# Convolutional attention, multi-head attention and top-2 expert feed-forward with normalisations

A Trainium2 kernel in raw Bass, and a series of changes to it. Each change is traced through the code, then its result is given.

The kernel runs as one Block of five engine queues: sync issues loads and the stores, and the tensor, vector, scalar and GpSimd queues compute, ordered across engines only by semaphores. PSUM is a single tensor of eight banks, addressed as `bank(n)` or in pairs as `slot(n)`. A banded convolutional attention over 16 tiles comes first, then `fold_products` multiplies value and output weights into `fold`, and a layer norm produces `xn`. The second attention follows the list `JOBS`: projections, scores and three extra jobs rotate through four PSUM slots, where `slot_free` waits for the earlier reader of a slot and `job_ps` announces each finished job. A second layer norm, softmax routing to two experts, a split-precision feed-forward and a third layer norm finish the work.

## The inputs

The reference program's inputs, by name, type and shape:

~~~text
x: float32 [2, 128, 32, 32]
L0_conv_wq: float32 [128, 128]
L0_conv_bq: float32 [128]
L0_conv_wk: float32 [128, 128]
L0_conv_bk: float32 [128]
L0_conv_wv: float32 [128, 128]
L0_conv_bv: float32 [128]
L0_conv_gamma: float32 [128]
L0_conv_beta: float32 [128]
L1_attn_Wqkv: float32 [128, 3072]
L1_attn_bqkv: float32 [3072]
L1_attn_W0: float32 [1024, 128]
L1_attn_b0: float32 [128]
L1_ffn_Wr: float32 [128, 8]
L1_ffn_br: float32 [8]
L1_ffn_W1: float32 [8, 128, 256]
L1_ffn_b1: float32 [8, 256]
L1_ffn_W2: float32 [8, 256, 128]
L1_ffn_b2: float32 [8, 128]
L1_ffn_gamma: float32 [128]
L1_ffn_beta: float32 [128]
~~~

## The kernel

This version passes the check below. Parts that the changes do not touch are left out, as marked.

~~~python
from contextlib import ExitStack
import concourse.bass as bass
from concourse import mybir
F32 = mybir.dt.float32
BF16 = mybir.dt.bfloat16
F32R = mybir.dt.float32r
U32 = mybir.dt.uint32
ALU = mybir.AluOpType
ACT = mybir.ActivationFunctionType
AX_X = mybir.AxisListType.X
P = 128
NEG = -1.0e30
BIG = 3.0e38
BAND_KEYS = 362
def build(nc, t):
    x_in, out = t["x"], t["out"]
    B, C, H, W = x_in.shape
    HW = H * W
    N = B * HW
    assert C == P and W == 32 and B == 2
    GN_SIZE = C // 32
    BAND = BAND_KEYS
    KEYS = 3 * P
    BLOCKS = HW // P
    RUN = 16
    LINES = HW // RUN
    SHEARED = HW + RUN * RUN
    BUFS = 4
    D = C
    HEADS = t["L1_attn_Wqkv"].shape[1] // (3 * D)
    GROUP_AT = [0]
    for r in range(3):
        GROUP_AT.append(GROUP_AT[-1] + (HW - r + 2) // 3)
    SCORE_SCALE = float(D) ** -0.5
    TILES = HW // P
    PER_IMAGE = TILES
    E = t["L1_ffn_Wr"].shape[1]
    FF = t["L1_ffn_W1"].shape[2]
    FC = FF // P
    TOPK = 2
    CAPACITY = float(-(-N * 1.25 // E))
# ... lines 42 to 50 left out
    def groups(section, image):
        first_row = (2 * section + image) * HW
        return [(GROUP_AT[r], GROUP_AT[r + 1], (first_row + r) % 3, (first_row + r) // 3) for r in range(3)]
    ctx = ExitStack()
    with ctx:
        def sb(name, shape, dt=F32):
            return ctx.enter_context(nc.sbuf_tensor(name, shape, dt))
        def sem(name):
            return ctx.enter_context(nc.semaphore(name))
        ps = ctx.enter_context(nc.psum_tensor("ps", [P, 8 * 512], F32))
        def bank(n, lo=0, hi=512, rows=P):
            return ps[0:rows, n * 512 + lo:n * 512 + hi]
        def slot(n, lo=0, hi=1024):
            return ps[:, n * 1024 + lo:n * 1024 + hi]
        ident = sb("ident", [P, P])
        ident_b = sb("ident_b", [P, P], BF16)
        ones = sb("ones", [P, P])
        mean_w = sb("mean_w", [P, P])
        group_w = sb("group_w", [P, P])
        apart_w = sb("apart_w", [P, P])
        head_sel = sb("head_sel", [9 * HEADS, HEADS, P], BF16)
        x = sb("x", [P, N])
        conv_wT = sb("conv_wT", [P, 3, C])
        conv_ws = sb("conv_ws", [P, 2, 3, C])
        conv_b = sb("conv_b", [P, 3, 2])
        NVEC = 8
        NROWS = NVEC + E * FC + E
        NCOLS = NROWS + 3 * HEADS
        cols = sb("cols", [P, NCOLS])
        VEC = {n: cols[:, i:i + 1] for i, n in enumerate(
# ... lines 81 to 94 left out
        with ExitStack() as conv_only:
            conv_k_hi, conv_k_lo = (
                conv_only.enter_context(nc.sbuf_tensor(n, [P, 2, HW], F32R)) for n in ("conv_k_hi", "conv_k_lo"))
# ... lines 98 to 104 left out
        ROWS = N // P
# ... lines 106 to 112 left out
        with ExitStack() as early:
            probs = early.enter_context(nc.sbuf_tensor("probs", [P, BUFS, KEYS], F32))
            probsT = early.enter_context(nc.sbuf_tensor("probsT", [P, BUFS, KEYS], F32))
            conv_q_hi = early.enter_context(nc.sbuf_tensor("conv_q_hi", [P, N], F32R))
            conv_q_lo = early.enter_context(nc.sbuf_tensor("conv_q_lo", [P, N], F32R))
        with ExitStack() as middle:
            kT_hi, kT_lo, qT_hi, qT_lo = (
                middle.enter_context(nc.sbuf_tensor(n, [P, 2, HW], F32R)) for n in ("kT_hi", "kT_lo", "qT_hi", "qT_lo"))
        with ExitStack() as values_phase:
            t1, _, xs = (values_phase.enter_context(nc.sbuf_tensor(n, shape, F32)) for n, shape in (
# ... lines 123 to 132 left out
        with ExitStack() as key_input:
            xk = key_input.enter_context(nc.sbuf_tensor("xk", [P, 2, HW], F32))
        fold = sb("fold", [P, HEADS, 3, D])
        with ExitStack() as conv_mask:
            band = conv_mask.enter_context(nc.sbuf_tensor("band_sb", [P, PER_IMAGE, BAND], BF16))
            wvT = conv_mask.enter_context(nc.sbuf_tensor("wvT", [P, HEADS, 3, C], F32))
# ... lines 139 to 154 left out
        FOLD_BANKS = 3 * HEADS // 4
        FOLD_AT = (6, 7, 1, 2, 6, 7)
        VB_BANK = 0
# ... lines 158 to 165 left out
        b2s = sb("b2s", [P, 2, TOPK])
        hid = conv_o[:, :].rearrange("p (n f c) -> p n f c", n=2, f=FC)
        tokens_out = xv[:, :, :].rearrange("p b n -> p (b n)")
        xq_in, xk_in = ([sem(f"{n}_landed{b}") for b in range(2)] for n in ("xq", "xk"))
        x_in_sem = sem("x_landed")
        mask_in = sem("mask_landed")
        conv_w_in, cols_in, wqkv_in, wvT_in, w0_in, ffn_in = (sem(n) for n in (
            "conv_w_landed", "cols_landed", "wqkv_landed", "wvT_landed", "w0_landed", "ffn_landed"))
        out_sem = sem("out_stored")
        consts, ident_made = sem("consts"), sem("ident_made")
        pool_step, dve_step = sem("pool_step"), sem("dve_step")
        gn_stats, gn_apart, gn_square, gn_var, gn_root, gn_rstd = (sem(n) for n in (
            "gn_stats", "gn_apart", "gn_square", "gn_var", "gn_root", "gn_rstd"))
        ws_ready = [sem(f"ws_ready{b}") for b in range(2)]
        cb_ps, cb_sb = (sem(n) for n in ("cb_ps", "cb_sb"))
        k_ps, k_sb, k_lo_sb, q_ps, q_sb, q_lo_sb, v_ps, v_sb = (sem(n) for n in (
            "k_ps", "k_sb", "k_lo_sb", "q_ps", "q_sb", "q_lo_sb", "v_ps", "v_sb"))
        zeroed, folded = sem("zeroed"), sem("folded")
        cs_ps, cg_sb, cm_sb, ce_sb, cr_sb, cn_sb, ct_ps, ct_sb, co_ps, cx_sb = (
# ... lines 185 to 190 left out
        def ln_sems(k):
            return {n: sem(f"ln{k}_{n}") for n in (
                "mean", "centred", "square", "var", "sqrt", "rstd", "spread", "out")}
        LN = [ln_sems(k) for k in range(3)]
# ... lines 195 to 207 left out
        LN_PARTS = [((0, 1), (2, 3)), ((0, 1), (2, 3)), ((0, 1, 2), (3,))]
        CONV_TILES = N // P
        LAG_T, LAG_V = 2, 3
        CONV_STEPS = CONV_TILES + LAG_V
        CHUNKS = HW // 512
        def score_bank(n):
            return n % 3
        def out_bank(n):
            return 3 + n % 3
        def conv_at(step, lag):
            return step - lag if 0 <= step - lag < CONV_TILES else None
        def of_chunk(c):
            return c // CHUNKS, c % CHUNKS * 512
        def shift_at(b, j):
            return bank((j - 1) % 3, 0, 1) if b == 0 else bank(4, j, j + 1)
        FIRST_JOBS = (("k", 0), ("q", 0), ("k", 1))
        STEP_JOB = {0: ("v", 0), 1: ("q", 1), 2: ("v", 1), 4: ("k", 2), 5: ("q", 2), 6: ("k", 3), 7: ("v", 2),
                    9: ("q", 3), 10: ("v", 3)}
        STEP_OF = {job: s for s, job in STEP_JOB.items()}
        JOB_BANK = dict(zip(FIRST_JOBS, (6, 7, 5))) | {job: 6 + n % 2 for n, job in enumerate(STEP_JOB.values())}
        PREVIOUS_IN_BANK = dict(zip(STEP_JOB.values(), FIRST_JOBS[:2] + tuple(STEP_JOB.values())))
        def sheared(b, i):
            start = conv_e[:, b, i * P:i * P + P]
            return bass.AP(tensor=start.tensor, offset=start.offset,
                           ap=[list(start.ap[0]), [RUN, P // RUN], [RUN + 1, RUN]])
        THIRDS = ((0, 22, 0), (22, 43, 2), (43, 64, 1))
        UNITS = 2 * HEADS
        SLOTS = 4
        def unit(u):
            return u // HEADS, u % HEADS
        def unit_jobs(u):
            jobs = []
            for n in range(TILES):
                if n == 1 and u + 1 < UNITS:
                    jobs += [("keys", u + 1, 0), ("queries", u + 1, 0)]
                for kind, at in EXTRA_AT.items():
                    if at == (u, n):
                        jobs.append((kind, 0, 0))
                jobs.append(("score", u, n))
            return jobs
        EXTRA_AT = {"spread": (0, 4), "biases": (1, 4), "turned": (HEADS + 1, 4)}
        JOBS = [("queries", 0, 0), ("keys", 0, 0)] + [job for u in range(UNITS) for job in unit_jobs(u)]
        JOB_AT = {job: g for g, job in enumerate(JOBS)}
        def job_slot(job):
            return JOB_AT[job] % SLOTS
        SUMS_SLOT = (3, 2)
        block = ctx.enter_context(nc.Block())
        @block.sync
        def _(sp):
            for b in range(2):
                sp.dma_start(xq[:, b * HW:(b + 1) * HW], t["x_queries"][:, b, :]).then_inc(xq_in[b], 16)
                sp.dma_start(xk[:, b, :], t["x_keys"][:, b, :]).then_inc(xk_in[b], 16)
            sp.wait_ge(xq_in[1], 16)
            sp.dma_start(wqkv[:, :, :, :], t["qkv_weights"]).then_inc(wqkv_in, 16)
            sp.dma_start(wvT[:, :, :, :], t["qkv_weights_T"]).then_inc(wvT_in, 16)
            sp.dma_start(w0[:, :, :], t["L1_attn_W0"].rearrange("(d h) c -> d h c", h=HEADS)).then_inc(w0_in, 16)
            sp.dma_start(x[:, :].rearrange("p (b n) -> p b n", b=2), x_in.rearrange("b c h w -> c b (h w)"))\
                .then_inc(x_in_sem, 16)
            sp.dma_start(w1[:, :, :], t["L1_ffn_W1"].rearrange("e c f -> c e f")).then_inc(ffn_in, 16)
            sp.dma_start(w2[:, :, :, :],
                         t["L1_ffn_W2"].rearrange("e (g f) c -> f e g c", f=P)).then_inc(ffn_in, 16)
            sp.dma_start(wr[:, :], t["L1_ffn_Wr"]).then_inc(ffn_in, 16)
            sp.dma_start(br[:, :], t["L1_ffn_br"].rearrange("(a e) -> a e", a=1)).then_inc(ffn_in, 16)
            of = out.rearrange("b c h w -> c b (h w)")
            for n in range(4):
                sp.wait_ge(out_ready, n + 1)
                b, half = n // 2, n % 2
                sp.dma_start(of[:, b, half * 512:(half + 1) * 512],
                             conv_o[:, n * 512:(n + 1) * 512]).then_inc(out_sem, 16)
            sp.wait_ge(out_sem, 64)
        @block.gpsimd
        def _(pool):
            g = nc.gpsimd
            count = [0]
            def step(inst):
                inst.then_inc(pool_step, 1)
                count[0] += 1
                pool.wait_ge(pool_step, count[0])
            g.memset(norm_eps[:, :], 1e-5).then_inc(norm_consts, 1)
            step(g.memset(ident[:, :], 0.0))
# ... lines 288 to 323 left out
            g.tensor_scalar(bqkv_q[:, :, :], bqkv[:, :, :], SCORE_SCALE, None, ALU.mult).then_inc(bq_ready, 1)
            pool.wait_ge(bn_aff, 1)
            pool.wait_ge(folded, 2)
            for lo, hi, _ in THIRDS:
# ... lines 328 to 333 left out
                pool.wait_ge(vb3_ready, 3 * part + 3)
                if rest is not None:
                    step(g.tensor_tensor(rest[:, :, :], src[:, :, :], vb3[:, :, part, 0, :], ALU.subtract))
            def queries_remainder(u):
                pool.wait_ge(q_full, 3 * u + 3)
                g.tensor_tensor(qT_lo[:, u % 2, :], queries_full, qT_hi[:, u % 2, :].bitcast(F32), ALU.subtract)\
                    .then_inc(q_split, 1)
            for u in range(UNITS):
                queries_remainder(u)
                if u == 1:
                    pool.wait_ge(LN[0]["out"], 4)
                    for image in range(2):
                        for lo, hi, _, tok in groups(2, image):
                            g.tensor_copy(xv[:, image, lo:hi], xn[:, tok:tok + hi - lo]).then_inc(xv_ready, 1)
            for c in range(4):
                pool.wait_ge(xn_hi_ready, c + 1)
                at = slice(c * 512, (c + 1) * 512)
                g.tensor_tensor(xn_lo[:, at], xn[:, at], xn_hi[:, at].bitcast(F32), ALU.subtract)\
                    .then_inc(xn_lo_ready, 1)
            pool.wait_ge(idx_ready, 2)
            pool.wait_ge(xs_used, UNITS)
            for b in range(2):
# ... lines 356 to 364 left out
        def _(act):
# ... lines 366 to 370 left out
            def load_table(function):
                n = probes[0]
                probes[0] += 1
                a.activation(table_probe[:, n:n + 1], ones[:, 0:1], function)
            act.wait_ge(consts, 2)
            load_table(ACT.Sqrt)
            def group_square(b):
                act.wait_ge(gn_apart, b + 1)
                a.activation(st[:, 16 + b:17 + b], bank(5 - 2 * b, 1, 2), ACT.Square).then_inc(gn_square, 1)
            def group_root(b):
                act.wait_ge(gn_var, b + 1)
                a.activation(st[:, 20 + b:21 + b], bank(3 + b, 2, 3), ACT.Sqrt, bias=norm_eps[:, :])\
                    .then_inc(gn_root, 1)
# ... lines 384 to 386 left out
            def take_keys(c):
                b, lo = of_chunk(c)
                act.wait_ge(k_ps, c + 1)
                a.activation(conv_k_hi[:, b, lo:lo + 512], bank(JOB_BANK["k", c]), ACT.Identity,
                             bias=conv_b[:, 1, b:b + 1]).then_inc(k_sb, 1)
            def take_queries(c):
                act.wait_ge(q_ps, c + 1)
                a.activation(conv_q_hi[:, c * 512:(c + 1) * 512], bank(JOB_BANK["q", c]), ACT.Identity,
                             bias=conv_b[:, 0, c // 2:c // 2 + 1]).then_inc(q_sb, 1)
            def take_job(kind, c):
                if kind == "k":
                    take_keys(c)
                elif kind == "q":
                    take_queries(c)
# ... lines 401 to 408 left out
            for s in range(CONV_STEPS):
# ... lines 410 to 432 left out
                if s == CONV_TILES:
                    load_table(ACT.Sqrt)
            def take_folded(n):
                act.wait_ge(f_m_ps, n + 1)
                a.copy(fold_flat[:, n * 512:(n + 1) * 512], bank(FOLD_AT[n])).then_inc(f_m_sb, 1)
            take_folded(0)
            take_folded(1)
            act.wait_ge(bn_stats, 1)
            a.activation(st[:, 26:27], st[:, 25:26], ACT.Sqrt, bias=norm_eps[:, :]).then_inc(bn_root, 1)
            act.wait_ge(bn_aff, 1)
            act.wait_ge(folded, 2)
            for lo, hi, _ in THIRDS:
                third = conv_e[:, 0, lo * RUN:hi * RUN]
                a.activation(third, third, ACT.Relu, scale=st[:, 30:31], bias=st[:, 31:32]).then_inc(bn_relu, 1)
            take_folded(2)
            take_folded(3)
            def square(k, c):
                act.wait_ge(LN[k]["centred"], c + 1)
                a.activation(squares[:, c * 512:(c + 1) * 512], centred[:, c * 512:(c + 1) * 512],
                             ACT.Square).then_inc(LN[k]["square"], 1)
            def root(k, n, var_bank):
                act.wait_ge(LN[k]["var"], n + 1)
                a.activation(rstd[:, n, :], bank(var_bank, 0, P, rows=ROWS), ACT.Sqrt, bias=norm_eps[0:ROWS, :])\
                    .then_inc(LN[k]["sqrt"], 1)
            act.wait_ge(norm_consts, 3)
            square(0, 0)
# ... lines 459 to 465 left out
            def evacuate_keys(u):
                b, h = unit(u)
                act.wait_ge(job_ps, JOB_AT["keys", u, 0] + 1)
                for lo, hi, j, _ in groups(1, b):
                    a.activation(kT_hi[:, u % 2, lo:hi], slot(job_slot(("keys", u, 0)), lo, hi), ACT.Identity,
                                 bias=bqkv[:, j, h:h + 1]).then_inc(k_hi, 1)
            def evacuate_queries(u):
                b, h = unit(u)
                act.wait_ge(job_ps, JOB_AT["queries", u, 0] + 1)
                if u:
                    act.wait_ge(q_split, u)
                else:
                    act.wait_ge(LN[0]["out"], 2)
                for dst, signal in ((qT_hi[:, u % 2, :], q_hi), (queries_full, q_full)):
                    for lo, hi, j, _ in groups(0, b):
                        a.activation(dst[:, lo:hi], slot(job_slot(("queries", u, 0)), lo, hi), ACT.Identity,
                                     bias=bqkv_q[:, j, h:h + 1], scale=SCORE_SCALE).then_inc(signal, 1)
            def exponential(u, n):
                col = u * TILES + n
# ... lines 485 to 489 left out
            def weights_exponential(b):
                act.wait_ge(a_sum, b + 1)
                at = slice(b * HEADS * TILES, (b + 1) * HEADS * TILES)
                a.activation(a_all[:, at], a_rest[:, at], ACT.Exp).then_inc(a_exp, 1)
            def take_turned(b, n):
                if b:
                    act.wait_ge(aT_ps, 1)
                else:
                    act.wait_ge(job_ps, JOB_AT["turned", 0, 0] + 1)
                a.copy(aT[:, b, :], bank(n, rows=9 * HEADS).bitcast(BF16)[:, 0:HW]).then_inc(aT_sb, 1)
            evacuate_queries(0)
            evacuate_keys(0)
            take_folded(4)
            take_folded(5)
            for u in range(UNITS):
                for n in range(TILES):
                    if n == 0 and u + 1 < UNITS:
                        evacuate_keys(u + 1)
                    if n == 1 and u + 1 < UNITS:
                        evacuate_queries(u + 1)
                    exponential(u, n)
                    if (u, n) == (HEADS, 4):
                        weights_exponential(0)
# ... lines 513 to 517 left out
            def add_beta(b):
                act.wait_ge(t1_ready, 3 * b + 3)
                at = slice(b * HW, (b + 1) * HW)
                a.activation(x1[:, at], t1[:, at], ACT.Identity, bias=VEC["L1_ffn_beta"]).then_inc(t1_beta, 1)
            def round_tokens(c):
                act.wait_ge(LN[1]["out"], c + 1)
                a.copy(xn_hi[:, c * 512:(c + 1) * 512], xn[:, c * 512:(c + 1) * 512]).then_inc(xn_hi_ready, 1)
# ... lines 525 to 537 left out
            for n, (src, e_at, col) in enumerate((
                    (bank(2, 0, 2 * E).rearrange("p (b e) -> p b e", b=2), 2, 0), (rt[:, 5, :, :], 6, 3))):
                act.wait_ge(r_in, n + 1)
                for b in range(2):
                    a.activation(rt[:, e_at, b, :], src[:, b, :], ACT.Exp, bias=rs_[:, col, b:b + 1],
                                 accum_out=rs_[:, col + 1, b:b + 1]).then_inc(r_exp, 1)
            act.wait_ge(r_in, 3)
            a.activation(rs_[:, 8, :], rs_[:, 7, :], ACT.Exp).then_inc(r_exp, 1)
            load_table(ACT.Gelu)
            def gelu(n):
# ... lines 548 to 555 left out
                for f in range(FC):
                    act.wait_ge(h_full, 2 * n + f + 1)
                    if n >= 2:
                        act.wait_ge(y_ps, n - 1)
                    a.copy(hid_hi[:, n % 2, f, :], hid[:, n % 2, f, :]).then_inc(h_sb, 1)
            for n in range(8):
                gelu(n)
                if n in (5, 7):
                    square(2, (n - 5) // 2)
            load_table(ACT.Sqrt)
            square(2, 2)
            root(2, 0, 0)
            square(2, 3)
            root(2, 1, 6)
        @block.tensor
        def _(pe):
            mm = nc.tensor.matmul
            pe.wait_ge(ident_made, 1)
            pe.wait_ge(consts, 4)
            def group_apart(b):
                pe.wait_ge(gn_stats, b + 1)
                mm(bank(5 - 2 * b, 1, 2), apart_w[:, :], st[:, 4 + 2 * b:5 + 2 * b], start=True, stop=True)
                mm(bank(5 - 2 * b, 0, 1), group_w[:, :], st[:, 4 + 2 * b:5 + 2 * b], start=True, stop=True)
                mm(bank(3 + b, 2, 3), group_w[:, :], st[:, 5 + 2 * b:6 + 2 * b], start=True, stop=False)\
                    .then_inc(gn_apart, 1)
            def group_variance(b):
                pe.wait_ge(gn_square, b + 1)
                mm(bank(3 + b, 2, 3), group_w[:, :], st[:, 16 + b:17 + b], start=False, stop=True)\
                    .then_inc(gn_var, 1)
            def mean_shift(b, j):
                mm(shift_at(b, j), conv_ws[:, b, j, :], st[:, 18 + b:19 + b],
                   start=True, stop=True).then_inc(cb_ps, 1)
            group_apart(0)
            group_variance(0)
            pe.wait_ge(conv_w_in, 16)
            def project_job(kind, c):
                to = JOB_BANK[kind, c]
                if kind == "v":
                    b, lo = of_chunk(c)
                    for k in range(4):
                        last = mm(bank(to, k * P, (k + 1) * P), xk[:, b, lo + k * P:lo + (k + 1) * P],
                                  conv_ws[:, b, 2, :], start=True, stop=True)
                    last.then_inc(v_ps, 1)
                elif kind == "k":
                    b, lo = of_chunk(c)
                    mm(bank(to), conv_ws[:, b, 1, :], xk[:, b, lo:lo + 512], start=True, stop=True)\
                        .then_inc(k_ps, 1)
                else:
                    mm(bank(to), conv_ws[:, c // 2, 0, :], xq[:, c * 512:(c + 1) * 512], start=True, stop=True)\
                        .then_inc(q_ps, 1)
            def taken(kind, c):
                pe.wait_ge({"k": k_lo_sb, "q": q_lo_sb, "v": v_sb}[kind], c + 1)
# ... lines 608 to 619 left out
            def step_job(s):
# ... lines 621 to 623 left out
                if STEP_JOB[s] == ("k", CHUNKS):
                    pe.wait_ge(ws_ready[1], 2)
                    pe.wait_ge(xk_in[1], 16)
                    pe.wait_ge(xq_in[1], 16)
                project_job(*STEP_JOB[s])
            pe.wait_ge(mask_in, 16)
# ... lines 630 to 685 left out
            last.then_inc(vb_ps, 1)
            def fold_products(n):
                if n >= 4:
                    pe.wait_ge(f_m_sb, n - 3)
                for m in range(4 * n, 4 * n + 4):
                    last = mm(bank(FOLD_AT[n], m % 4 * D, (m % 4 + 1) * D), wvT[:, m // 3, m % 3, :], w0[:, m // 3, :],
                              start=True, stop=True)
                last.then_inc(f_m_ps, 1)
            pe.wait_ge(wvT_in, 16)
            for job in (("q", 2 * CHUNKS - 1), ("v", 2 * CHUNKS - 1)):
                taken(*job)
            for n in range(4):
                fold_products(n)
            def channel_means(k, c, source, name, n):
                mm(bank(n), mean_w[:, :], source[:, c * 512:(c + 1) * 512], start=True, stop=True)\
                    .then_inc(LN[k][name], 1)
            def variances(k, part, n, c):
                chunks = LN_PARTS[k][part]
                pe.wait_ge(LN[k]["square"], c + 1)
                for i in range(4 * c, 4 * c + 4):
                    last = mm(bank(n, 0, P, rows=ROWS), mean_window[:, ROWS - 1 - i:2 * ROWS - 1 - i],
                              squares[:, i * P:(i + 1) * P], start=i == 4 * chunks[0],
                              stop=i == 4 * chunks[-1] + 3)
                if c == chunks[-1]:
                    last.then_inc(LN[k]["var"], 1)
            def spread(k, c, n):
                part = [c in chunks for chunks in LN_PARTS[k]].index(True)
                pe.wait_ge(LN[k]["rstd"], part + 1)
                for i in range(4 * c, 4 * c + 4):
                    last = mm(bank(n, i % 4 * P, (i % 4 + 1) * P), row_sel[:, i, :], rstd[:, part, :],
                              start=True, stop=True)
                last.then_inc(LN[k]["spread"], 1)
            pe.wait_ge(norm_consts, 3)
            pe.wait_ge(cx_sb, CONV_TILES)
            pe.wait_ge(x1_ready, 3)
            channel_means(0, 0, x1, "mean", 3)
            channel_means(0, 1, x1, "mean", 4)
            pe.wait_ge(x1_ready, 6)
            channel_means(0, 2, x1, "mean", 5)
            pe.wait_ge(f_m_sb, 1)
            channel_means(0, 3, x1, "mean", 6)
            pe.wait_ge(f_m_sb, 2)
            variances(0, 0, 7, 0)
            variances(0, 0, 7, 1)
            pe.wait_ge(vb_sb, 1)
            variances(0, 1, 0, 2)
            variances(0, 1, 0, 3)
            pe.wait_ge(LN[0]["centred"], 2)
            spread(0, 0, 3)
            spread(0, 1, 4)
            pe.wait_ge(LN[0]["sqrt"], 2)
            def slot_free(g):
                if g < SLOTS:
# ... lines 739 to 744 left out
                elif kind == "queries":
                    pe.wait_ge(q_full, 3 * u + 3)
                elif kind == "spread":
                    pe.wait_ge(LN[0]["out"], 4)
# ... lines 749 to 752 left out
            def project(kind, u):
                b, h = unit(u)
                section = 1 if kind == "keys" else 0
                slot_free(JOB_AT[kind, u, 0])
                for at, n, j, tok in segments(section, b):
                    last = mm(slot(job_slot((kind, u, 0)), at, at + n), wqkv[:, h, j, :], xn[:, tok:tok + n],
                              start=True, stop=True)
                last.then_inc(job_ps, 1)
            def scores(u, tile):
                slot_free(JOB_AT["score", u, tile])
                if tile == 0:
                    pe.wait_ge(k_split, u + 1)
                    pe.wait_ge(q_split, u + 1)
                rows_ = slice(tile * P, (tile + 1) * P)
                keys_hi, keys_lo = kT_hi[:, u % 2, rows_], kT_lo[:, u % 2, rows_]
                for half in range(2):
                    at = slice(half * 512, (half + 1) * 512)
                    tgt = slot(job_slot(("score", u, tile)), half * 512, (half + 1) * 512)
                    mm(tgt, keys_hi, qT_hi[:, u % 2, at], start=True, stop=False)
                    mm(tgt, keys_hi, qT_lo[:, u % 2, at], start=False, stop=False)
                    last = mm(tgt, keys_lo, qT_hi[:, u % 2, at], start=False, stop=True)
                last.then_inc(job_ps, 1)
            def turn(b, n, signal):
                pe.wait_ge(a3_ready, 3 * b + 3)
                tgt = bank(n, rows=9 * HEADS).bitcast(BF16)
                for i in range(TILES):
                    last = nc.tensor.transpose(tgt[:, i * P:(i + 1) * P],
                                               a3[:, b * TILES + i, :, :, :].rearrange("p q a h -> p (q a h)"),
                                               ident_b[:, :])
                last.then_inc(signal, 1)
            def spread_rest(n):
                pe.wait_ge(LN[0]["rstd"], 2)
# ... lines 785 to 793 left out
                last.then_inc(job_ps, 1)
            pe.wait_ge(wqkv_in, 16)
            pe.wait_ge(LN[0]["out"], 1)
            pe.wait_ge(f_m_sb, 3)
            project("queries", 0)
            pe.wait_ge(LN[0]["out"], 2)
            pe.wait_ge(f_m_sb, 4)
            project("keys", 0)
            pe.wait_ge(LN[0]["centred"], 4)
            fold_products(4)
            fold_products(5)
            for g, (kind, u, n) in enumerate(JOBS):
                if g < 2:
                    continue
                if g == SLOTS - 1:
                    pe.wait_ge(f_m_sb, FOLD_BANKS)
                if kind == "score":
                    scores(u, n)
                elif kind == "spread":
                    slot_free(g)
                    spread_rest(2 * (g % SLOTS))
                elif kind == "biases":
                    slot_free(g)
                    turn_biases(2 * (g % SLOTS))
                elif kind == "turned":
# ... lines 819 to 863 left out
                    pe.wait_ge(t1_ready, 3)
                    channel_means(1, 0, t1, "mean", 6)
                    channel_means(1, 1, t1, "mean", 7)
                if u == 14:
                    pe.wait_ge(LN[1]["centred"], 2)
                    variances(1, 0, 6, 0)
                    variances(1, 0, 6, 1)
            spread(1, 0, 6)
            spread(1, 1, 7)
            pe.wait_ge(t1_ready, 6)
            channel_means(1, 2, t1, "mean", 4)
            channel_means(1, 3, t1, "mean", 5)
            variances(1, 1, 0, 2)
            variances(1, 1, 0, 3)
            spread(1, 2, 1)
            spread(1, 3, 3)
            pe.wait_ge(ffn_in, 64)
            for c in range(4):
                pe.wait_ge(mb_ready, c + 1)
                b = c // 2
                mm(bank(2, b * E, (b + 1) * E), mbb[:, c, :], wr[:, :], start=c % 2 == 0, stop=False)
                if c % 2:
                    last = mm(bank(2, b * E, (b + 1) * E), ones[0:1, :], br[:, :], start=False, stop=True)
            last.then_inc(lg_ps, 1)
            def hidden(n):
                b, half, k = n // 4, n // 2 % 2, n % 2
                pe.wait_ge(w1_ready, 2 * (b * TOPK + k) + 2)
                pe.wait_ge(xn_lo_ready, n // 2 + 1)
                if n >= 2:
                    pe.wait_ge(h_full, 2 * n - 2)
                at = slice((n // 2) * 512, (n // 2 + 1) * 512)
                for f in range(FC):
                    of = slice(f * P, (f + 1) * P)
                    tgt = bank(2 * (n % 2) + f)
                    mm(tgt, w1_hi[:, b, k, of], xn_hi[:, at], start=True, stop=False)
                    mm(tgt, w1_hi[:, b, k, of], xn_lo[:, at], start=False, stop=False)
                    mm(tgt, w1_lo[:, b, k, of], xn_hi[:, at], start=False, stop=True).then_inc(h_ps, 1)
            def outputs(n):
                b, half, k = n // 4, n // 2 % 2, n % 2
                c = n // 2
                pe.wait_ge(h_sb, 2 * n + 2)
                pe.wait_ge(h_lo, 2 * n + 2)
                pe.wait_ge(w2_ready, 4 * (b * TOPK + k) + 4)
                if k == 0 and c >= 2:
                    pe.wait_ge(u_ready, c - 1)
                for f in range(FC):
                    tgt = bank(4 + c % 2)
                    mm(tgt, w2_hi[:, b, k, f, :], hid_hi[:, n % 2, f, :], start=(k == 0 and f == 0), stop=False)
                    mm(tgt, w2_hi[:, b, k, f, :], hid_lo[:, n % 2, f, :], start=False, stop=False)
                    last = mm(tgt, w2_lo[:, b, k, f, :], hid_hi[:, n % 2, f, :], start=False,
                              stop=(k == 1 and f == FC - 1))
                last.then_inc(y_ps, 1)
            def last_means(c):
                pe.wait_ge(u_ready, c + 1)
                if c >= 2:
                    pe.wait_ge(LN[2]["centred"], c - 1)
                channel_means(2, c, tokens_out, "mean", 6 + c % 2)
            hidden(0)
            hidden(1)
            for n in range(8):
                outputs(n)
                if n + 2 < 8:
                    hidden(n + 2)
                if n in (2, 4, 6):
                    last_means(n // 2 - 1)
                if n == 6:
                    variances(2, 0, 0, 0)
                    variances(2, 0, 0, 1)
            variances(2, 0, 0, 2)
            last_means(3)
            for c in range(3):
                spread(2, c, 1 + c)
            pe.wait_ge(u_ready, 4)
            variances(2, 1, 6, 3)
            spread(2, 3, 4)
        @block.vector
        def _(dve):
            v = nc.vector
            count = [0]
            def step(inst):
                inst.then_inc(dve_step, 1)
                count[0] += 1
                dve.wait_ge(dve_step, count[0])
            def image_stats(b):
                dve.wait_ge(xq_in[b], 16)
                for half in range(2):
                    at = b * HW + half * 512
                    v.bn_stats(bn6[:, 2 * b + half, :], xq[:, at:at + 512]).then_inc(dve_step, 1)
                count[0] += 2
                dve.wait_ge(dve_step, count[0])
                v.bn_aggr(st[:, 4 + 2 * b:6 + 2 * b], bn6[:, 2 * b:2 * b + 2, :]).then_inc(gn_stats, 1)
            def image_rstd(b):
                dve.wait_ge(gn_var, b + 1)
                v.tensor_copy(st[:, 18 + b:19 + b], bank(5 - 2 * b, 0, 1)).then_inc(gn_rstd, 1)
                dve.wait_ge(gn_root, b + 1)
                v.reciprocal(st[:, 22 + b:23 + b], st[:, 20 + b:21 + b]).then_inc(gn_rstd, 1)
# ... lines 960 to 986 left out
            def queries_lo(c):
                dve.wait_ge(q_sb, c + 1)
                at = slice(c * 512, (c + 1) * 512)
                v.scalar_tensor_tensor(conv_q_lo[:, at], bank(JOB_BANK["q", c]), conv_b[:, 0, c // 2:c // 2 + 1],
                                       conv_q_hi[:, at].bitcast(F32), ALU.add, ALU.subtract).then_inc(q_lo_sb, 1)
            def values_of(c):
                b, lo = c // CHUNKS, c % CHUNKS * 4
                dve.wait_ge(v_ps, c + 1)
                v.tensor_copy(vtok[:, b, lo:lo + 4, :].rearrange("p n c -> p (n c)"), bank(JOB_BANK["v", c]))\
                    .then_inc(v_sb, 1)
            take_job = {"k": keys_lo, "q": queries_lo, "v": values_of}
            stats = [0]
            def channel_stats(b, lo, hi, tiles):
                dve.wait_ge(cx_sb, tiles)
                v.bn_stats(bn6[:, stats[0], :], conv_e[:, b, lo:hi]).then_inc(dve_step, 1)
                stats[0] += 1
                count[0] += 1
            def fold_sheared(b):
                dve.wait_ge(cx_sb, (b + 1) * PER_IMAGE)
                v.tensor_tensor(conv_e[:, b, 0:SHEARED - HW], conv_e[:, b, 0:SHEARED - HW], conv_e[:, b, HW:SHEARED],
                                ALU.add).then_inc(folded, 1)
                dve.wait_ge(folded, b + 1)
# ... lines 1009 to 1051 left out
            channel_stats(1, 0, 256, 16)
            dve.wait_ge(dve_step, count[0])
            v.bn_aggr(st[:, 24:26], bn6[:, :, :]).then_inc(bn_stats, 1)
            dve.wait_ge(bn_stats, 1)
            step(v.tensor_scalar(st[:, 27:28], st[:, 24:25], -1.0, None, ALU.mult))
            dve.wait_ge(bn_root, 1)
            step(v.reciprocal(st[:, 28:29], st[:, 26:27]))
            step(v.tensor_tensor(st[:, 30:31], st[:, 28:29], VEC["L0_conv_gamma"], ALU.mult))
            v.scalar_tensor_tensor(st[:, 31:32], st[:, 30:31], st[:, 27:28], VEC["L0_conv_beta"], ALU.mult, ALU.add)\
                .then_inc(bn_aff, 1)
            dve.wait_ge(vb_ps, 1)
            v.tensor_copy(vb[:, :, :], bank(VB_BANK, 0, 3 * HEADS).rearrange("p (h j) -> p j h", j=3)).then_inc(vb_sb, 1)
            dve.wait_ge(x_in_sem, 16)
            for b in range(2):
                for n, (lo, hi, first) in enumerate(THIRDS):
# ... lines 1067 to 1069 left out
                    if b == 0:
                        dve.wait_ge(bn_relu, n + 1)
                        inst = v.tensor_tensor(x1_at, x_at, third, ALU.add)
                    else:
# ... lines 1074 to 1076 left out
            def centre(k, c, source, n):
                dve.wait_ge(LN[k]["mean"], c + 1)
                v.tensor_tensor(centred[:, c * 512:(c + 1) * 512], source[:, c * 512:(c + 1) * 512], bank(n),
                                ALU.subtract).then_inc(LN[k]["centred"], 1)
            def reciprocals(k, n):
                dve.wait_ge(LN[k]["sqrt"], n + 1)
                v.reciprocal(rstd[:, n, :], rstd[:, n, :]).then_inc(LN[k]["rstd"], 1)
            def normalise(k, c, spread_bank, out_to, sums=None):
                dve.wait_ge(LN[k]["spread"], c + 1)
                at = slice(c * 512, (c + 1) * 512)
                if sums is None:
# ... lines 1088 to 1098 left out
            def turned_biases(n):
                dve.wait_ge(job_ps, JOB_AT["biases", 0, 0] + 1)
                v.tensor_copy(vbT[:, :, :], bank(n, rows=9 * HEADS).bitcast(BF16)[:, 0:3 * P]
                              .rearrange("k (j p) -> k j p", j=3)).then_inc(vbT_sb, 1)
            def keys_remainder(u):
                b, h = unit(u)
                dve.wait_ge(k_hi, 3 * u + 3)
                for lo, hi, j, _ in groups(1, b):
                    inst = v.scalar_tensor_tensor(kT_lo[:, u % 2, lo:hi], slot(job_slot(("keys", u, 0)), lo, hi),
# ... lines 1108 to 1121 left out
            def of_image(tile, b):
                return tile[:, b * HEADS * TILES:(b + 1) * HEADS * TILES]
            def by_tile(tile, b):
                return of_image(tile, b).rearrange("p (h n) -> p n h", h=HEADS)
# ... lines 1126 to 1131 left out
            def weights_part(b, n, source):
                v.tensor_copy(a3[:, b * TILES:(b + 1) * TILES, :, n, :],
                              of_image(source, b).rearrange("p (h n o) -> p n o h", h=HEADS, o=1)
                              .broadcast_to([P, TILES, 3, HEADS])).then_inc(a3_ready, 1)
            def weights_first(b):
                dve.wait_ge(a_exp, b + 1)
                step(v.tensor_tensor(of_image(a_all, b), of_image(a_all, b), of_image(sum_all, b), ALU.mult))
                weights_part(b, 0, a_all)
# ... lines 1140 to 1145 left out
            for u in range(UNITS):
                for n in range(TILES):
# ... lines 1148 to 1150 left out
                    if (u, n) == EXTRA_AT["spread"]:
                        dve.wait_ge(job_ps, JOB_AT["spread", 0, 0] + 1)
                        place = 2 * job_slot(("spread", 0, 0))
                        for c in (2, 3):
# ... lines 1155 to 1203 left out
            def chunk_mean(c):
                dve.wait_ge(LN[1]["out"], c + 1)
                v.tensor_scalar(mbb[:, c, :], ones[:, :], mb[:, c:c + 1], 1.0 / HW, ALU.mult, ALU.mult)\
                    .then_inc(mb_ready, 1)
# ... lines 1208 to 1214 left out
            def softmax_input(src, col):
                v.tensor_reduce(rs_[:, col, :], src, AX_X, ALU.max, negate=True).then_inc(r_in, 1)
            def softmax_output(n, e_at, out_at, col):
                dve.wait_ge(r_exp, n)
                step(v.reciprocal(rs_[:, col + 1, :], rs_[:, col, :]))
                for b in range(2):
                    v.tensor_scalar(rt[:, out_at, b, :], rt[:, e_at, b, :], rs_[:, col + 1, b:b + 1], None,
                                    ALU.mult).then_inc(dve_step, 1)
                count[0] += 2
                dve.wait_ge(dve_step, count[0])
            dve.wait_ge(lg_ps, 1)
            softmax_input(bank(2, 0, 2 * E).rearrange("p (b e) -> p b e", b=2), 0)
# ... lines 1227 to 1233 left out
            count[0] += 2
            dve.wait_ge(dve_step, count[0])
            softmax_input(rt[:, 5, :, :], 3)
            softmax_output(4, 6, 7, 4)
            for b in range(2):
                v.max(rt[:, 8, b, :], rt[:, 7, b, :]).then_inc(dve_step, 1)
            count[0] += 2
            dve.wait_ge(dve_step, count[0])
            for b in range(2):
                v.max_index(top_i[:, b, :], rt[:, 8, b, :], rt[:, 7, b, :]).then_inc(idx_ready, 1)
            v.tensor_tensor(rs_[:, 7, :], rt[:, 8, :, 1], rt[:, 8, :, 0], ALU.subtract).then_inc(r_in, 1)
            dve.wait_ge(r_exp, 5)
            step(v.tensor_scalar(rs_[:, 9, :], rs_[:, 8, :], 1.0, None, ALU.add))
            step(v.reciprocal(rs_[:, 10, :], rs_[:, 9, :]))
            step(v.tensor_tensor(rs_[:, 11, :], rs_[:, 8, :], rs_[:, 10, :], ALU.mult))
            dve.wait_ge(t1_beta, 2)
            def second_layer(b):
# ... lines 1251 to 1264 left out
                step(v.tensor_tensor(b2sum[:, b:b + 1], b2s[:, b, 0:1], b2s[:, b, 1:2], ALU.add))
            dve.wait_ge(idx_ready, 2)
            second_layer(0)
            def finish(c):
# ... lines 1269 to 1272 left out
            def hidden_remainder(n):
                for f in range(FC):
                    dve.wait_ge(h_sb, 2 * n + f + 1)
                    if n >= 2:
                        dve.wait_ge(y_ps, n - 1)
# ... lines 1278 to 1303 left out
_INS = ["x", "L0_conv_wq", "L0_conv_bq", "L0_conv_wk", "L0_conv_bk", "L0_conv_wv", "L0_conv_bv",
# ... lines 1305 to 1307 left out
def kernel(**inputs):
# ... lines 1309 to 1314 left out
    for name in _INS:
        a = np.ascontiguousarray(inputs[name])
        arrays[f"in_{name}"] = a
        tensors[name] = nc.dram_tensor(f"in_{name}", a.shape, mybir.dt.from_np(a.dtype), kind="ExternalInput").ap()
    tensors["out"] = nc.dram_tensor("out_0", inputs["x"].shape, F32, kind="ExternalOutput").ap()
# ... lines 1320 to 1349 left out
    for name, a in layouts.items():
        arrays[f"laid_{name}"] = np.ascontiguousarray(a)
        tensors[name] = nc.dram_tensor(f"laid_{name}", a.shape, mybir.dt.from_np(a.dtype), kind="ExternalInput").ap()
# ... lines 1353 to 1356 left out
~~~

## The check

Each version is built for the chip and then run in the instruction-level simulator with its race detector on. The run must end, and the outputs must be finite and agree with the reference within bounds. A version can fail by a data race (a PSUM bank conflict among them), a semaphore race, a deadlock, NaN or inf, wrong values, a read of memory that it has not written, or a refusal by the build. The simulator fills memory that was never written with NaN and refuses most reads of bytes that still belong to an earlier tile.

## Change 1, to the kernel above

This one passes the check and is taken as given; some later changes start from it.

~~~diff
--- before.py
+++ after.py
@@ -65,6 +65,7 @@
         ident = sb("ident", [P, P])
         ident_b = sb("ident_b", [P, P], BF16)
         ones = sb("ones", [P, P])
+        filler = sb("filler", [P, 512], BF16)
         mean_w = sb("mean_w", [P, P])
         group_w = sb("group_w", [P, P])
         apart_w = sb("apart_w", [P, P])
@@ -172,6 +173,7 @@
         conv_w_in, cols_in, wqkv_in, wvT_in, w0_in, ffn_in = (sem(n) for n in (
             "conv_w_landed", "cols_landed", "wqkv_landed", "wvT_landed", "w0_landed", "ffn_landed"))
         out_sem = sem("out_stored")
+        filler_made = sem("filler_made")
         consts, ident_made = sem("consts"), sem("ident_made")
         pool_step, dve_step = sem("pool_step"), sem("dve_step")
         gn_stats, gn_apart, gn_square, gn_var, gn_root, gn_rstd = (sem(n) for n in (
@@ -444,8 +446,8 @@
             for lo, hi, _ in THIRDS:
                 third = conv_e[:, 0, lo * RUN:hi * RUN]
                 a.activation(third, third, ACT.Relu, scale=st[:, 30:31], bias=st[:, 31:32]).then_inc(bn_relu, 1)
-            take_folded(2)
-            take_folded(3)
+            for n in range(2, FOLD_BANKS):
+                take_folded(n)
             def square(k, c):
                 act.wait_ge(LN[k]["centred"], c + 1)
                 a.activation(squares[:, c * 512:(c + 1) * 512], centred[:, c * 512:(c + 1) * 512],
@@ -499,8 +501,6 @@
                 a.copy(aT[:, b, :], bank(n, rows=9 * HEADS).bitcast(BF16)[:, 0:HW]).then_inc(aT_sb, 1)
             evacuate_queries(0)
             evacuate_keys(0)
-            take_folded(4)
-            take_folded(5)
             for u in range(UNITS):
                 for n in range(TILES):
                     if n == 0 and u + 1 < UNITS:
@@ -570,6 +570,13 @@
         @block.tensor
         def _(pe):
             mm = nc.tensor.matmul
+            def keep_warm(n, count):
+                for _ in range(count):
+                    mm(bank(n), filler[:, 0:P], filler[:, :], start=True, stop=True)
+            pe.wait_ge(filler_made, 1)
+            keep_warm(7, 12)
+            pe.wait_ge(xq_in[0], 16)
+            keep_warm(7, 3)
             pe.wait_ge(ident_made, 1)
             pe.wait_ge(consts, 4)
             def group_apart(b):
@@ -586,7 +593,9 @@
                 mm(shift_at(b, j), conv_ws[:, b, j, :], st[:, 18 + b:19 + b],
                    start=True, stop=True).then_inc(cb_ps, 1)
             group_apart(0)
+            keep_warm(7, 1)
             group_variance(0)
+            keep_warm(7, 2)
             pe.wait_ge(conv_w_in, 16)
             def project_job(kind, c):
                 to = JOB_BANK[kind, c]
@@ -694,8 +703,11 @@
             pe.wait_ge(wvT_in, 16)
             for job in (("q", 2 * CHUNKS - 1), ("v", 2 * CHUNKS - 1)):
                 taken(*job)
-            for n in range(4):
+            for n in range(FOLD_BANKS):
                 fold_products(n)
+            for signal, count, times in ((bn_root, 1, 3), (bn_aff, 1, 3), (bn_relu, 1, 3), (bn_relu, 2, 2)):
+                pe.wait_ge(signal, count)
+                keep_warm(5, times)
             def channel_means(k, c, source, name, n):
                 mm(bank(n), mean_w[:, :], source[:, c * 512:(c + 1) * 512], start=True, stop=True)\
                     .then_inc(LN[k][name], 1)
@@ -722,9 +734,9 @@
             channel_means(0, 1, x1, "mean", 4)
             pe.wait_ge(x1_ready, 6)
             channel_means(0, 2, x1, "mean", 5)
-            pe.wait_ge(f_m_sb, 1)
+            pe.wait_ge(f_m_sb, 5)
             channel_means(0, 3, x1, "mean", 6)
-            pe.wait_ge(f_m_sb, 2)
+            pe.wait_ge(f_m_sb, 6)
             variances(0, 0, 7, 0)
             variances(0, 0, 7, 1)
             pe.wait_ge(vb_sb, 1)
@@ -800,13 +812,14 @@
             pe.wait_ge(f_m_sb, 4)
             project("keys", 0)
             pe.wait_ge(LN[0]["centred"], 4)
-            fold_products(4)
-            fold_products(5)
+            keep_warm(5, 3)
+            pe.wait_ge(q_full, 2)
+            keep_warm(5, 5)
+            pe.wait_ge(k_hi, 2)
+            keep_warm(5, 7)
             for g, (kind, u, n) in enumerate(JOBS):
                 if g < 2:
                     continue
-                if g == SLOTS - 1:
-                    pe.wait_ge(f_m_sb, FOLD_BANKS)
                 if kind == "score":
                     scores(u, n)
                 elif kind == "spread":
@@ -870,13 +883,16 @@
                     variances(1, 0, 6, 1)
             spread(1, 0, 6)
             spread(1, 1, 7)
+            keep_warm(2, 4)
             pe.wait_ge(t1_ready, 6)
             channel_means(1, 2, t1, "mean", 4)
             channel_means(1, 3, t1, "mean", 5)
             variances(1, 1, 0, 2)
             variances(1, 1, 0, 3)
+            keep_warm(2, 5)
             spread(1, 2, 1)
             spread(1, 3, 3)
+            keep_warm(0, 6)
             pe.wait_ge(ffn_in, 64)
             for c in range(4):
                 pe.wait_ge(mb_ready, c + 1)
@@ -885,6 +901,10 @@
                 if c % 2:
                     last = mm(bank(2, b * E, (b + 1) * E), ones[0:1, :], br[:, :], start=False, stop=True)
             last.then_inc(lg_ps, 1)
+            keep_warm(0, 4)
+            for signal, count, times in ((r_exp, 2, 6), (r_in, 2, 4), (r_exp, 4, 4), (idx_ready, 2, 6)):
+                pe.wait_ge(signal, count)
+                keep_warm(0, times)
             def hidden(n):
                 b, half, k = n // 4, n // 2 % 2, n % 2
                 pe.wait_ge(w1_ready, 2 * (b * TOPK + k) + 2)
@@ -920,6 +940,9 @@
                 channel_means(2, c, tokens_out, "mean", 6 + c % 2)
             hidden(0)
             hidden(1)
+            keep_warm(7, 8)
+            pe.wait_ge(h_sb, 1)
+            keep_warm(7, 4)
             for n in range(8):
                 outputs(n)
                 if n + 2 < 8:
@@ -931,10 +954,14 @@
                     variances(2, 0, 0, 1)
             variances(2, 0, 0, 2)
             last_means(3)
+            keep_warm(5, 3)
             for c in range(3):
                 spread(2, c, 1 + c)
             pe.wait_ge(u_ready, 4)
             variances(2, 1, 6, 3)
+            keep_warm(5, 4)
+            pe.wait_ge(LN[2]["sqrt"], 2)
+            keep_warm(5, 4)
             spread(2, 3, 4)
         @block.vector
         def _(dve):
@@ -944,6 +971,7 @@
                 inst.then_inc(dve_step, 1)
                 count[0] += 1
                 dve.wait_ge(dve_step, count[0])
+            v.memset(filler[:, :], 1.0).then_inc(filler_made, 1)
             def image_stats(b):
                 dve.wait_ge(xq_in[b], 16)
                 for half in range(2):
~~~

## Change 2, to the kernel above

~~~diff
--- before.py
+++ after.py
@@ -245,7 +245,7 @@
                         jobs.append((kind, 0, 0))
                 jobs.append(("score", u, n))
             return jobs
-        EXTRA_AT = {"spread": (0, 4), "biases": (1, 4), "turned": (HEADS + 1, 4)}
+        EXTRA_AT = {"spread": (1, 4), "biases": (2, 4), "turned": (HEADS + 1, 4)}
         JOBS = [("queries", 0, 0), ("keys", 0, 0)] + [job for u in range(UNITS) for job in unit_jobs(u)]
         JOB_AT = {job: g for g, job in enumerate(JOBS)}
         def job_slot(job):
@@ -340,7 +340,7 @@
                     .then_inc(q_split, 1)
             for u in range(UNITS):
                 queries_remainder(u)
-                if u == 1:
+                if u == 2:
                     pool.wait_ge(LN[0]["out"], 4)
                     for image in range(2):
                         for lo, hi, _, tok in groups(2, image):
~~~

The change moves the "spread" job from unit 0 to unit 1, the "biases" job from unit 1 to unit 2, and the `xv` copies on GpSimd from `u == 1` to `u == 2`. Two things are to be checked: whether the waits on `LN[0]["out"]` and `q_split` form no cycle in the new order, and whether each shifted `job_slot` is free when its job writes it.

In the new list, `queries` of unit 2 is job 14, "spread" job 18 and "biases" job 29. GpSimd runs `queries_remainder` for units 0, 1 and 2, then waits for `LN[0]["out"]` at 4, whose last two counts the vector engine makes from job 18. Up to job 18 the tensor queue asks for `q_split` at 2, in `scores(1, 0)`, and `evacuate_queries(2)` asks for the same. Remainder 2 needs `q_full` at 9, which comes from job 14. All of that stands ahead of GpSimd's wait. `q_split` at 4 is first needed for units 3 and 4, after job 22. No circle closes.

Job g uses slot g % 4. Job 18 takes slot 2 from job 14, and the `queries` branch of `slot_free` waits for `q_full` at 9. Job 29 takes slot 1 from job 25, the queries of unit 3, with `q_full` at 12. Job 22 follows "spread" in slot 2 and waits for `LN[0]["out"]` at 4. The evacuations and `place` look their slots up through `job_slot`, and numbers from 30 on are unchanged.

Verdict: it passes the check.

Result: the version passed the check.

## Change 3, on top of change 1

~~~diff
--- before.py
+++ after.py
@@ -247,7 +247,7 @@
                         jobs.append((kind, 0, 0))
                 jobs.append(("score", u, n))
             return jobs
-        EXTRA_AT = {"spread": (0, 4), "biases": (1, 4), "turned": (HEADS + 1, 4)}
+        EXTRA_AT = {"spread": (1, 4), "biases": (2, 4), "turned": (HEADS + 1, 4)}
         JOBS = [("queries", 0, 0), ("keys", 0, 0)] + [job for u in range(UNITS) for job in unit_jobs(u)]
         JOB_AT = {job: g for g, job in enumerate(JOBS)}
         def job_slot(job):
@@ -342,7 +342,7 @@
                     .then_inc(q_split, 1)
             for u in range(UNITS):
                 queries_remainder(u)
-                if u == 1:
+                if u == 2:
                     pool.wait_ge(LN[0]["out"], 4)
                     for image in range(2):
                         for lo, hi, _, tok in groups(2, image):
@@ -954,7 +954,7 @@
                     variances(2, 0, 0, 1)
             variances(2, 0, 0, 2)
             last_means(3)
-            keep_warm(5, 3)
+            keep_warm(0, 3)
             for c in range(3):
                 spread(2, c, 1 + c)
             pe.wait_ge(u_ready, 4)
~~~

The change moves the "spread" and "biases" jobs and the `xv` copies one unit later, and sends the three filler matmuls after `last_means(3)` to bank 0 instead of bank 5. Two things are to be checked: whether `root(2, 0, 0)` has read its variances from bank 0 before the filler writes there, and whether the waits on `LN[0]["out"]` and `q_split` form no cycle.

`variances(2, 0, 0, 2)` ends the sum in bank 0 and raises `LN[2]["var"]` to 1. On the scalar queue `root(2, 0, 0)` waits for that count alone and then reads `bank(0, 0, P, rows=ROWS)`, 16 partitions. The tensor queue meanwhile moves to `last_means(3)`, which waits for `u_ready` at 4 and `LN[2]["centred"]` at 2, and then to `keep_warm(0, 3)`. Neither wait is on `LN[2]["sqrt"]`. The first wait that depends on the root is `LN[2]["rstd"]` in `spread(2, 0, 1)`, behind the filler.

So three matmuls of 512 columns over 128 partitions write bank 0 with no printed wait placing them after the read. The Trainium skill's PSUM page makes two engines in one bank and quadrant at once a collision, reads included. Should the filler land first, the root reads sums of 128 products of 1.0 instead of variances.

GpSimd waits for `LN[0]["out"]` after `queries_remainder(2)`, while "spread", job 18, needs `q_split` only at 2, so no cycle forms. The conflict in bank 0 remains.

Verdict: it fails with a data race.

Result: the version failed with a data race.

~~~text
PsumBankConflict: PSUM bank conflict (core 0): Activation READ(ps) and the earlier PE WRITE(ps) both use PSUM bank 0, partitions 0-31, and nothing orders them: the earlier instruction is PE instruction #1549 and engine Activation is only synchronized with PE instructions through #1545. Two engines may not access one 2048-byte PSUM bank within the same 32-partition quadrant at the same time, reads included and whether or not their bytes overlap (here partitions 0-127 on PE and 0-15 on Activation): the bank is one single-ported RAM per partition and the hardware does not arbitrate. On trn2 the NEFF runs to completion and NRT reports TRAINIUM_NC_ERROR_TYPE_PSUM_COLLISION (NRT_EXEC_COMPLETED_WITH_ERR, code 1004), a colliding read can return corrupted data and a colliding Activation or DVE write is mostly dropped; measured for every pairing of a PE write, an Activation read or write and a DVE read or write in one block, clean across quadrants and across banks. Order the two with a semaphore wait, or put them on different banks. (neuron-cc's scheduler fences such pairs, in a pass concourse does not run; Tile serializes the accesses to each PSUM bank.)
[cut]
~~~

## Change 4, on top of change 1

~~~diff
--- before.py
+++ after.py
@@ -247,7 +247,7 @@
                         jobs.append((kind, 0, 0))
                 jobs.append(("score", u, n))
             return jobs
-        EXTRA_AT = {"spread": (0, 4), "biases": (1, 4), "turned": (HEADS + 1, 4)}
+        EXTRA_AT = {"spread": (1, 4), "biases": (2, 4), "turned": (HEADS + 1, 4)}
         JOBS = [("queries", 0, 0), ("keys", 0, 0)] + [job for u in range(UNITS) for job in unit_jobs(u)]
         JOB_AT = {job: g for g, job in enumerate(JOBS)}
         def job_slot(job):
@@ -342,7 +342,7 @@
                     .then_inc(q_split, 1)
             for u in range(UNITS):
                 queries_remainder(u)
-                if u == 1:
+                if u == 2:
                     pool.wait_ge(LN[0]["out"], 4)
                     for image in range(2):
                         for lo, hi, _, tok in groups(2, image):
@@ -446,8 +446,8 @@
             for lo, hi, _ in THIRDS:
                 third = conv_e[:, 0, lo * RUN:hi * RUN]
                 a.activation(third, third, ACT.Relu, scale=st[:, 30:31], bias=st[:, 31:32]).then_inc(bn_relu, 1)
-            for n in range(2, FOLD_BANKS):
-                take_folded(n)
+            take_folded(2)
+            take_folded(3)
             def square(k, c):
                 act.wait_ge(LN[k]["centred"], c + 1)
                 a.activation(squares[:, c * 512:(c + 1) * 512], centred[:, c * 512:(c + 1) * 512],
@@ -501,6 +501,8 @@
                 a.copy(aT[:, b, :], bank(n, rows=9 * HEADS).bitcast(BF16)[:, 0:HW]).then_inc(aT_sb, 1)
             evacuate_queries(0)
             evacuate_keys(0)
+            take_folded(4)
+            take_folded(5)
             for u in range(UNITS):
                 for n in range(TILES):
                     if n == 0 and u + 1 < UNITS:
~~~

The change moves the "spread" and "biases" jobs and the `xv` copies one unit later, and puts `take_folded(4)` and `take_folded(5)` after `evacuate_queries(0)` and `evacuate_keys(0)`. Two things are to be checked: whether GpSimd's wait for `LN[0]["out"]` at `u == 2` can be met, and whether `f_m_sb` can reach 5 and 6 while the tensor queue waits ahead of `channel_means(0, 3, x1, "mean", 6)`.

GpSimd runs `queries_remainder` for units 0, 1 and 2 before its wait for `LN[0]["out"]` at 4. The last two counts follow "spread", now job 18, and the jobs up to it need `q_split` only at 2, so the move by itself closes no circle. The first remainder, however, needs `q_full` at 3, which only `evacuate_queries(0)` raises.

On the scalar queue `take_folded(0)` to `take_folded(3)` bring `f_m_sb` to 4. The other two copies now stand behind `evacuate_queries(0)`, which waits for `job_ps` at 1, the signal of `project("queries", 0)`. On the tensor queue that projection lies below `pe.wait_ge(f_m_sb, 5)`, the wait ahead of `channel_means(0, 3, x1, "mean", 6)`.

The circle is closed. The tensor queue waits for the fifth copy; that copy sits behind the evacuation in an in-order queue; the evacuation waits for a projection the tensor queue has yet to issue. `f_m_sb` stays at 4. The fourth mean is never written, so the vector engine's `centre` for chunk 3 stops as well, and GpSimd stays on `q_full`.

Verdict: it deadlocks.

Result: the version deadlocked.

~~~text
DeadlockException: Deadlock detected!
simulate(): machine quiescent with 39 timeline(s) still parked — deadlock:
  core 0 I-145: parked on SemWait { wait: SyncWait { sync_type: semaphore, id: 189, ant_name: Some("q_full"), wait_mode: sem_ge_imm, wait_value: Some(3), wait_reg: None }, receive_overhead_ns: 35 }
  core 0 I-147: parked on DeviceAcquire { device: Engine { engine: Pool, component: WAIT_STAGE }, role: OTHER, parts: DeviceParts { mask: 65535, mode: 0 } }
  core 0 I-149: parked on DeviceAcquire { device: Engine { engine: Pool, component: WAIT_STAGE }, role: OTHER, parts: DeviceParts { mask: 65535, mode: 0 } }
  core 0 I-151: parked on DeviceAcquire { device: Engine { engine: Pool, component: WAIT_STAGE }, role: OTHER, parts: DeviceParts { mask: 65535, mode: 0 } }
[cut]
~~~

## Change 5, on top of change 1

~~~diff
--- before.py
+++ after.py
@@ -247,7 +247,7 @@
                         jobs.append((kind, 0, 0))
                 jobs.append(("score", u, n))
             return jobs
-        EXTRA_AT = {"spread": (0, 4), "biases": (1, 4), "turned": (HEADS + 1, 4)}
+        EXTRA_AT = {"spread": (1, 4), "biases": (2, 4), "turned": (HEADS + 1, 4)}
         JOBS = [("queries", 0, 0), ("keys", 0, 0)] + [job for u in range(UNITS) for job in unit_jobs(u)]
         JOB_AT = {job: g for g, job in enumerate(JOBS)}
         def job_slot(job):
@@ -342,7 +342,7 @@
                     .then_inc(q_split, 1)
             for u in range(UNITS):
                 queries_remainder(u)
-                if u == 1:
+                if u == 2:
                     pool.wait_ge(LN[0]["out"], 4)
                     for image in range(2):
                         for lo, hi, _, tok in groups(2, image):
~~~

The change moves the "spread" job to unit 1 and the "biases" job to unit 2, and has GpSimd make its `xv` copies at `u == 2`. Two things are to be checked: whether each shifted `job_slot` has been read out before its next job writes it, and whether GpSimd's wait for `LN[0]["out"]` holds back no `queries_remainder` that the "spread" job depends on.

Job g writes slot g % 4. Moving the two extras puts "spread" at job 18 and "biases" at job 29; jobs 8 to 29 are renumbered and those from 30 on keep their numbers. Job 18 takes slot 2 from job 14, the queries of unit 2, and `slot_free` waits for `q_full` at 3*2+3 = 9. Job 29 takes slot 1 from job 25, the queries of unit 3, with `q_full` at 12. Job 22 is next in slot 2 after "spread" and waits for `LN[0]["out"]` at 4. `evacuate_keys`, `evacuate_queries` and the vector engine's `place` get their slots from `job_slot`, so readers move with writers.

GpSimd now completes `queries_remainder(2)` and only then waits for `LN[0]["out"]` at 4. Ahead of job 18 the tensor queue wants `q_split` at 2 in `scores(1, 0)`, and `evacuate_queries(2)` wants 2; remainders 0 and 1 supply both. `scores(2, 0)`, job 23, wants 3, which remainder 2 has given. The first need for 4 comes after job 22. The wait holds back nothing that "spread" needs.

Verdict: it passes the check.

Result: the version passed the check.

## Change 6, on top of change 5

~~~diff
--- before.py
+++ after.py
@@ -883,16 +883,13 @@
                     variances(1, 0, 6, 1)
             spread(1, 0, 6)
             spread(1, 1, 7)
-            keep_warm(2, 4)
             pe.wait_ge(t1_ready, 6)
             channel_means(1, 2, t1, "mean", 4)
             channel_means(1, 3, t1, "mean", 5)
             variances(1, 1, 0, 2)
             variances(1, 1, 0, 3)
-            keep_warm(2, 5)
             spread(1, 2, 1)
             spread(1, 3, 3)
-            keep_warm(0, 6)
             pe.wait_ge(ffn_in, 64)
             for c in range(4):
                 pe.wait_ge(mb_ready, c + 1)
~~~

The change removes three bursts of filler matmuls, two into bank 2 and one into bank 0, from the second layer norm up to the `ffn_in` wait. Two things are to be checked: whether the logits groups in bank 2 start correctly without the filler writes before them, and whether the remaining waits alone order every bank that `variances`, `spread` and `channel_means` reuse there.

The logits matmul into bank 2 has `start=c % 2 == 0`. At c = 0 it clears the bank's written bits and overwrites its E columns; c = 1 and the `br` matmul add to them. At c = 2 the second group starts in the next E columns. That clears the first group's bits too, but the Trainium skill's PSUM page says bits are cleared, not data, and the first group is complete by then. Neither group uses what the filler left. The filler wrote bank 2 earlier on this same queue, so every reader it stood behind precedes the logits as well.

`keep_warm` contains no `then_inc` and no wait, so its removal takes no edge away. `t1_ready` at 6 still precedes the means in banks 4 and 5. `variances(1, 1, 0, 2)` and its successor wait for `LN[1]["square"]` at 3 and 4. Both later `spread` calls wait for `LN[1]["rstd"]` at 2, made after the root has read bank 0, and the remaining `keep_warm(0, 4)` stands behind them. `mb_ready` at 4 follows `LN[1]["out"]` at 4, when banks 1 and 3 have been used.

Verdict: it passes the check.

Result: the version passed the check.
